# A change to a kernel

A Trainium2 kernel in raw Bass. Each change is traced through the code before it is run; then its result is given, and at the end why.

## The inputs

From the reference program:

~~~python
kernel_name = 'mk_vit_tower_postln_d2_tok_img256_r4_fbe535'
~~~

The reference program's inputs, by name, type and shape:

~~~text
x: float32 [4, 64, 56, 56]
L0_tok_W1: float32 [576, 64]
L0_tok_b1: float32 [64]
L0_tok_W2: float32 [64, 576]
L0_tok_b2: float32 [576]
L0_tok_W3: float32 [576, 64]
L0_tok_b3: float32 [64]
L0_attn_norm1_g: float32 [64]
L0_attn_norm1_b: float32 [64]
L0_attn_conv_w: float32 [64, 1, 3]
L0_attn_conv_b: float32 [64]
L0_attn_in_proj_w: float32 [256, 64]
L0_attn_ssm_conv_w: float32 [128, 1, 4]
L0_attn_ssm_conv_b: float32 [128]
L0_attn_x_proj_w: float32 [68, 128]
L0_attn_dt_proj_w: float32 [128, 4]
L0_attn_dt_proj_b: float32 [128]
L0_attn_A_log: float32 [128, 32]
L0_attn_Dp: float32 [128]
L0_attn_out_proj_w: float32 [64, 128]
L0_attn_norm2_g: float32 [64]
L0_attn_norm2_b: float32 [64]
L0_attn_mlp_w1: float32 [256, 64]
L0_attn_mlp_b1: float32 [256]
L0_attn_mlp_w2: float32 [64, 256]
L0_attn_mlp_b2: float32 [64]
L0_ffn_W1: float32 [64, 256]
L0_ffn_b1: float32 [256]
L0_ffn_Wg: float32 [256, 8]
L0_ffn_bg: float32 [8]
L0_ffn_Wd: float32 [8, 256, 64]
L0_ffn_bd: float32 [8, 64]
L1_attn_W_qkv: float32 [64, 192]
L1_attn_b_qkv: float32 [192]
L1_ffn_attention_mask: float32 [8, 1, 1, 1024]
L1_ffn_wr: float32 [64, 1]
L1_ffn_br: float32 [1]
L1_ffn_w1: float32 [64, 256]
L1_ffn_b1: float32 [256]
L1_ffn_w2: float32 [256, 64]
L1_ffn_b2: float32 [64]
~~~

## The kernel

This version passes the check below. Parts that the changes do not touch are left out, as marked.

~~~python
from contextlib import ExitStack
import concourse.bass as bass
import numpy as np
from concourse import mybir
ALU = mybir.AluOpType
ACT = mybir.ActivationFunctionType
F32 = mybir.dt.float32
BF16 = mybir.dt.bfloat16
U32 = mybir.dt.uint32
AX_X = mybir.AxisListType.X
B, C, IMG = 4, 64, 56
L = IMG * IMG
T = B * L
ROWS = 8
CH = ROWS * IMG
NJ = L // CH
PW = IMG + 2
E, N_STATE, DT_RANK = 128, 32, 4
HID = 256
N_EXP = 8
HEADS, HD = 8, 8
EPS = 1e-5
LEAD = 2
def pairs(eng):
    with eng.Fori(0, 2) as half:
        with eng.Fori(0, NJ) as j:
            yield half * NJ + j, half, j
class Done:
    def __init__(self, sem, lead=LEAD):
        self.sem, self.lead = sem, lead
    def start(self, eng):
        eng.sem_inc(self.sem, self.lead)
    def wait(self, eng, n):
        eng.wait_ge(self.sem, n + (1 + self.lead))
    def wait_free(self, eng, n, depth=None):
        eng.wait_ge(self.sem, n + (1 + self.lead - (depth or self.lead)))
class Order:
    def __init__(self, eng, sem, per_iteration):
        self.eng, self.sem, self.per = eng, sem, per_iteration
    def at(self, iteration):
        self.base, self.k = iteration * self.per, 0
# ... lines 42 to 46 left out
class Place:
    def __init__(self, nc, stage, ctx, sems):
        self.nc, self.stage, self.ctx, self.sems = nc, stage, ctx, sems
    def sb(self, name, shape, dt=F32):
        return self.ctx.enter_context(self.nc.sbuf_tensor(f"sb_{self.stage}_{name}", shape, dt))
    def bank(self, name, dt=F32):
        return self.ctx.enter_context(self.nc.psum_tensor(f"{self.stage}_{name}", [128, 512], dt))
    def sem(self, name):
        self.sems.append(self.nc.alloc_semaphore(name=f"{self.stage}_{name}"))
        return self.sems[-1]
    def done(self, name, lead=LEAD):
        return Done(self.sem(name), lead)
def pad_image(nc, sems, A):
    with ExitStack() as ctx:
        m = Place(nc, "pad", ctx, sems)
        img = m.sb("img", [128, 2, PW, PW])
        zeroed, loaded, stored = m.sem("zeroed"), m.sem("loaded"), m.sem("stored")
        block = ctx.enter_context(nc.Block())
        @block.vector
        def _(dve):
            dve.memset(img[:], 0.0).then_inc(zeroed, 1)
# ... lines 68 to 79 left out
def tokenize(nc, sems, A):
    NT, RING = 5, 4
    STEPS = B * NT
    with ExitStack() as ctx:
        m = Place(nc, "tok", ctx, sems)
        w1, w3 = m.sb("w1", [128, NT, C]), m.sb("w3", [128, NT, 128])
# ... lines 86 to 94 left out
        w_in, cleared = m.sem("w_in"), m.sem("cleared")
# ... lines 96 to 99 left out
        block = ctx.enter_context(nc.Block())
        rows = [128] * 4 + [64]
        def patch(b, k):
            src, off = (left, k * PW) if k < 3 else (right, 0 if k == 3 else 2 * PW)
# ... lines 104 to 124 left out
        def _(pe):
# ... lines 126 to 129 left out
            def hidden_layer(j, b):
                pe.wait_ge(patches_in[b], j * 64 + 64)
                hidden.wait_free(pe, j * B + b)
                for k in range(NT):
                    mm = pe.matmul(psH[b % 2][0:C, 0:CH], w1[0:rows[k], k, :], patch(b, k),
# ... lines 135 to 188 left out
        def _(dve):
            prods.start(dve)
            dve.memset(h1[C:128, :, :], 0.0).then_inc(cleared, 1)
            with dve.Fori(0, NJ) as j:
                for q in range(STEPS):
# ... lines 194 to 199 left out
                    dve.tensor_tensor(gated[0:r, q % RING, :].rearrange("c (r w) -> c r w", w=IMG), patch(b, k),
                                      gate[0:r, q % RING, :].rearrange("c (r w) -> c r w", w=IMG),
                                      ALU.mult).then_inc(prods.sem, 1)
        @block.gpsimd
        def _(pool):
            with pool.Fori(0, NJ) as j:
                for b in range(B):
                    h0_done.wait(pool, j * B + b)
                    pool.dma_start(A["h0"][:, bass.ds(b * L + j * CH, CH)], h0[:, b, :]).then_inc(h0_out[b], 16)
            for b in range(B):
# ... lines 210 to 216 stand in the diff
        eps, gb, zero = m.sb("eps", [128, 1]), m.sb("gb", [128, 2]), m.sb("zero", [C, 2])
        x, sq, y, ln, rstd, nrm = (m.sb(n, [128, UNITS, NCH]) for n in ("x", "sq", "y", "ln", "rstd", "nrm"))
        ps_cen = [m.bank(f"ps_cen{u}") for u in range(UNITS)]
        ps_var = [m.bank(f"ps_var{u}") for u in range(UNITS)]
        w_in, ready, padded = m.sem("w_in"), m.sem("ready"), m.sem("padded")
# ... lines 222 to 230 stand in the diff
            with eng.Fori(0, ITER) as k:
                for u in range(UNITS + skew):
                    yield k, u
        def columns(k, u, s, width, first):
            return bass.ds(k * (2 * NCH) + (u // 2 * NCH + (2 * s + u % 2) * width + first), NCH)
        @block.sync
        def _(sp):
            sp.dma_start(center[:], A["c_center"]).then_inc(w_in, 16)
            sp.dma_start(mean[:], A["c_mean"]).then_inc(w_in, 16)
            sp.dma_start(eps[:], A["c_eps"]).then_inc(w_in, 16)
            if affine is not None:
# ... lines 242 to 247 stand in the diff
                    sp.dma_start(x[C * s:C * s + C, u, :], A[src][:, columns(k, u, s, L, 0)]).then_inc(x_in[u], 16)
        @block.tensor
# ... lines 250 to 266 stand in the diff
                d.start(act)
            act.preload_act_table_set("natural_log_exp_and_others")
            act.wait_ge(w_in, 16 * n_w)
            for k, u in units(act, 3):
                if u < UNITS:
                    cen_mm.wait(act, k * UNITS + u)
                    var_mm.wait_free(act, k * UNITS + u)
                    act.activation(sq[:, u, :], ps_cen[u][:, 0:NCH], ACT.Square).then_inc(squares.sem, 1)
                if 2 <= u < UNITS + 2:
                    v = u - 2
                    var_mm.wait(act, k * UNITS + v)
                    rstds.wait_free(act, k * UNITS + v)
                    act.activation(ln[:, v, :], ps_var[v][:, 0:NCH], ACT.Ln, bias=eps[:]).then_inc(lns.sem, 1)
                if u >= 3:
                    v = u - 3
                    lns.wait(act, k * UNITS + v)
                    nrms.wait_free(act, k * UNITS + v)
                    act.activation(rstd[:, v, :], ln[:, v, :], ACT.Exp, scale=-0.5).then_inc(rstds.sem, 1)
        @block.vector
# ... lines 286 to 304 stand in the diff
                    dve.wait_ge(y_out[v], k * 32)
                    dve.tensor_scalar(y[:, v, :], nrm[:, v, :], gb[:, 0:1], gb[:, 1:2], ALU.mult,
                                      ALU.add).then_inc(y_done.sem, 1)
        @block.gpsimd
        def _(pool):
            if pad:
                pool.wait_ge(ready, 1)
                for b in range(B):
                    for at in (b * span, b * span + pad + L):
                        pool.dma_start(A[dst][:, at:at + pad], zero[:, 0:pad],).then_inc(padded, 16)
# ... lines 315 to 323 stand in the diff
    with ExitStack() as ctx:
        m = Place(nc, "inp", ctx, sems)
        cw, cb = m.sb("cw", [C, 3]), m.sb("cb", [C, 1])
        w_in_proj = m.sb("w_in_proj", [C, 2 * E])
        sw, sbias = m.sb("sw", [E, 4]), m.sb("sbias", [E, 1])
# ... lines 329 to 338 left out
        w_in = m.sem("w_in")
# ... lines 340 to 346 left out
        block = ctx.enter_context(nc.Block())
# ... lines 348 to 352 left out
        def _(sp):
            for t, a in weights:
                sp.dma_start(t[:], A[a]).then_inc(w_in, 16)
            with sp.Fori(0, NJ) as j:
                for b in range(B):
                    hc_done.wait_free(sp, j * B + b)
                    sp.dma_start(win[:, b, :],
                                 A["hn"][:, bass.ds(j * CH + b * (L + 4) + 1, CH + 2)]).then_inc(win_in[b], 16)
        @block.vector
        def _(dve):
# ... lines 363 to 368 left out
            order = Order(dve, dve_steps, 6 * B)
# ... lines 370 to 451 left out
        def _(pool):
            with pool.Fori(0, NJ) as j:
                for b in range(B):
                    dt_done.wait(pool, j * B + b)
                    pool.dma_start(A["mamba"][:, :, bass.ds(j * CH + b * L, CH)], res[:, b, :, :]).then_inc(out[b], 16)
            for b in range(B):
                pool.wait_ge(out[b], 16 * NJ)
def step_sizes(nc, sems, A):
    with ExitStack() as ctx:
        m = Place(nc, "dts", ctx, sems)
        NU = 4
# ... lines 463 to 465 left out
        val, rest = m.sb("val", [E, NU, 2, CH]), m.sb("rest", [E, NU, 2, CH])
        parts = m.sb("parts", [E, NU, 2, 3, CH], BF16)
        x_in = [m.sem(f"x_in{i}") for i in range(NU)]
        out = [m.sem(f"out{i}") for i in range(NU)]
        e_done, w_done, l_done, vals, firsts, rests, seconds, all_done = (
            m.done(n, NU) for n in ("e_done", "w_done", "l_done", "vals", "firsts", "rests", "seconds", "all_done"))
        act_steps, dve_steps = m.sem("act_steps"), m.sem("dve_steps")
        block = ctx.enter_context(nc.Block())
        ITER = T // CH // NU
        @block.sync
        def _(sp):
            with sp.Fori(0, ITER) as k:
                for i in range(NU):
                    cols = bass.ds(k * (NU * CH) + i * CH, CH)
                    vals.wait_free(sp, k * NU + i)
                    for t, row in ((x, DTP_ROW), (u, U_ROW)):
                        sp.dma_start(t[:, i, :], A["mamba"][:, row, cols]).then_inc(x_in[i], 16)
# ... lines 483 to 541 left out
        def _(pool):
            with pool.Fori(0, ITER) as k:
                for i in range(NU):
                    all_done.wait(pool, k * NU + i)
                    pool.dma_start(A["dt_parts"][:, :, :, bass.ds(k * (NU * CH) + i * CH, CH)].rearrange("e v i t -> e (v i) t"),
                                   parts[:, i, :, :, :].rearrange("e v i t -> e (v i) t")).then_inc(out[i], 16)
            for i in range(NU):
                pool.wait_ge(out[i], 16 * ITER)
def selective_scan(nc, sems, A):
    G = E // DT_RANK
# ... lines 552 to 561 left out
        last = m.sb("last", [128, B * G])
# ... lines 563 to 570 left out
        w_in, a_ready, cleared = m.sem("w_in"), m.sem("a_ready"), m.sem("cleared")
# ... lines 572 to 576 left out
        y_done, steps = m.done("y_done"), m.sem("steps")
        block = ctx.enter_context(nc.Block())
# ... lines 579 to 681 left out
            def store(j, b):
                y_done.wait(pool, j * B + b)
                pool.dma_start(A["yz"][:, bass.ds(j * CH + b * L, CH)], yz[:, b % 2, :]).then_inc(out[b % 2], 16)
# ... lines 685 to 701 left out
        ps = [m.bank(f"ps{p}") for p in range(2)]
        w_in = m.sem("w_in")
        x_in = [m.sem(f"x_in{p}") for p in range(2)]
        out = [m.sem(f"out{p}") for p in range(2)]
        mm, added = m.done("mm"), m.done("added")
        block = ctx.enter_context(nc.Block())
        @block.sync
        def _(sp):
            sp.dma_start(w[:], A["out_proj_w"]).then_inc(w_in, 16)
            with sp.Fori(0, T // CH // 2) as k:
                for p in range(2):
                    added.wait_free(sp, k * 2 + p)
                    for t, a in ((yz, "yz"), (h0, "h0")):
                        sp.dma_start(t[:, p, :], A[a][:, bass.ds(k * (2 * CH) + p * CH, CH)]).then_inc(x_in[p], 16)
        @block.tensor
        def _(pe):
            mm.start(pe)
            pe.wait_ge(w_in, 16)
            with pe.Fori(0, T // CH // 2) as k:
                for p in range(2):
                    pe.wait_ge(x_in[p], k * 32 + 32)
                    added.wait_free(pe, k * 2 + p)
                    pe.matmul(ps[p][0:C, 0:CH], w[:], yz[:, p, :], start=True, stop=True).then_inc(mm.sem, 1)
        @block.vector
        def _(dve):
            added.start(dve)
            with dve.Fori(0, T // CH // 2) as k:
                for p in range(2):
                    dve.wait_ge(x_in[p], k * 32 + 32)
                    dve.wait_ge(out[p], k * 16)
                    mm.wait(dve, k * 2 + p)
                    dve.tensor_tensor(h1[:, p, :], ps[p][0:C, 0:CH], h0[:, p, :], ALU.add).then_inc(added.sem, 1)
        @block.gpsimd
        def _(pool):
            with pool.Fori(0, T // CH // 2) as k:
                for p in range(2):
                    added.wait(pool, k * 2 + p)
                    pool.dma_start(A["h1"][:, bass.ds(k * (2 * CH) + p * CH, CH)], h1[:, p, :]).then_inc(out[p], 16)
            for p in range(2):
                pool.wait_ge(out[p], 16 * (T // CH // 2))
def mlp(nc, sems, A, name, src, dst, weights, func, table, adds=(), gate=None):
    U = 4
    with ExitStack() as ctx:
        m = Place(nc, name, ctx, sems)
        w1, w2 = m.sb("w1", [128, HID]), m.sb("w2", [128, 2, 128])
        b1, b2 = m.sb("b1", [128, 2]), m.sb("b2", [C, 1])
        ones = m.sb("ones", [1, 128])
# ... lines 749 to 755 left out
        w_in, filled = m.sem("w_in"), m.sem("filled")
        x_in = [m.sem(f"x_in{u}") for u in range(U)]
        out = [m.sem(f"out{u}") for u in range(U)]
        hid_mm, hidden, y_mm, y_read, y_done = (m.done(n, U) for n in ("hid_mm", "hidden", "y_mm", "y_read", "y_done"))
        gate_mm, gates, steps = m.done("gate_mm", U), m.done("gates", U), m.sem("steps")
        block = ctx.enter_context(nc.Block())
        n_in = 16 * (1 + len(adds) + (gate is not None))
        K = T // CH // U
# ... lines 764 to 855 left out
        def _(pool):
            with pool.Fori(0, K) as k:
                for u in range(U):
                    y_done.wait(pool, k * U + u)
                    pool.dma_start(A[dst][:, bass.ds(k * (U * CH) + u * CH, CH)], y2[:, u, :]).then_inc(out[u], 16)
            for u in range(U):
                pool.wait_ge(out[u], 16 * K)
def experts(nc, sems, A):
    TT, NTT, U = 112, 4, 4
    with ExitStack() as ctx:
        m = Place(nc, "moe", ctx, sems)
        w1, b1 = m.sb("w1", [C, HID]), m.sb("b1", [128, 2])
        wg, bg = m.sb("wg", [128, 2, N_EXP]), m.sb("bg", [1, N_EXP])
        wd, bd = m.sb("wd", [128, 2, N_EXP * C]), m.sb("bd", [N_EXP, C])
        ones, ident = m.sb("ones", [1, TT]), m.sb("ident", [128, 128])
# ... lines 871 to 881 left out
        w_in, filled = m.sem("w_in"), m.sem("filled")
        x_in = [m.sem(f"x_in{u}") for u in range(U)]
# ... lines 884 to 887 left out
        w_mm, w_copied, o_mm, t2_done = (m.done(n, U) for n in ("w_mm", "w_copied", "o_mm", "t2_done"))
        steps = m.sem("steps")
        block = ctx.enter_context(nc.Block())
        K = T // CH // U
# ... lines 892 to 912 left out
        def _(pe):
# ... lines 914 to 936 left out
            def products(k, c):
                n, p = k * U + c, c % 2
                for t in range(NTT):
# ... lines 940 to 942 left out
                    for i in range(2):
                        mm = pe.matmul(ps_y[s][0:TT, :], hid[:, p, i, tok], wd[:, i, :], start=i == 0, stop=i == 1)
                    mm.then_inc(y_mm.sem, 1)
            def turn_weights(k, c):
# ... lines 947 to 949 left out
                for t in range(NTT):
                    mm = pe.matmul(ps_w[0:N_EXP, TT * t:TT * t + TT], wt[:, p, t, :], ident[0:TT, 0:TT],
                                   start=True, stop=True)
                mm.then_inc(w_mm.sem, 1)
            def turn_picked(k, c):
# ... lines 955 to 958 left out
                for t in range(NTT):
                    tok = slice(TT * t, TT * t + TT)
                    pe.matmul(ps_t[0:C, tok], o[:, p, t, :], ident[0:TT, 0:TT], start=True, stop=False)
                    mm = pe.matmul(ps_t[0:C, tok], bd[:], wt_t[:, p, tok], start=False, stop=True)
# ... lines 963 to 1001 left out
        def _(dve):
# ... lines 1003 to 1006 left out
            order = Order(dve, steps, U * 9)
            def add(k, c):
# ... lines 1009 to 1012 left out
            with dve.Fori(0, K) as k:
                order.at(k)
                for c in range(U):
# ... lines 1016 to 1032 left out
                    for t in range(NTT + 1):
# ... lines 1034 to 1040 left out
                        if t:
# ... lines 1042 to 1045 left out
                            dve.reduce_sum(o[:, p, t1, :], picked[:, t1 % 2, :, :].rearrange("p e c -> p c e"),
                                           AX_X).then_inc(reduced.sem, 1)
# ... lines 1048 to 1051 left out
        def _(pool):
            with pool.Fori(0, K) as k:
                for c in range(U):
                    t2_done.wait(pool, k * U + c)
                    pool.dma_start(A["t2"][:, bass.ds(k * (U * CH) + c * CH, CH)], t2[:, c % 2, :]).then_inc(out[c % 2], 16)
            for p in range(2):
                pool.wait_ge(out[p], 16 * K * U // 2)
KT = 128
NKT = -(-L // KT)
LP = NKT * KT
PROD = 6 * HD
ROW_TOP, ROW_MAX = PROD, PROD + 1
KROWS = PROD + 3
STAIR = 1664
# ... lines 1066 to 1135 stand in the diff
            dve.wait_ge(flagged, 2)
# ... lines 1137 to 1219 stand in the diff
        self.maxima = []
        for t in range(NKT):
            keys = L
            if skip:
                keys = half if (t + 1) * KT <= half else min(L, (t + 1) * KT)
# ... lines 1225 to 1227 left out
        self.parts = max(sum(t == u for u, _, _ in self.maxima) for t in range(NKT))
        self.groups = []
        for c in range(NJ):
# ... lines 1231 to 1233 left out
        self.NM, self.NG = len(self.maxima), len(self.groups)
        self.first = [i == 0 or g[0] != self.groups[i - 1][0] for i, g in enumerate(self.groups)]
        self.last = self.first[1:] + [True]
    def order(self, attend=True, maxima=True):
        done, end, joined_at = 0, 0.95 * self.NG, None
        for i in range(self.NG + 2 if attend else 0):
            for h in range(2):
# ... lines 1241 to 1252 left out
                done = upto
# ... lines 1254 to 1264 left out
def attention(nc, sems, A):
    half, n_heads = L // 2, B * HEADS
    with ExitStack() as ctx:
# ... lines 1268 to 1273 left out
        ident_f = m.sb("ident_f", [128, 128])
        pm, mx = m.sb("pm", [128, 2, NKT, 7]), m.sb("mx", [128, 2, NKT])
        neg, parts = m.sb("neg", [NKT, 2, KT]), m.sb("parts", [NKT, 2, 2, KT], BF16)
        NP, NS, NR = 4, 2, 3
        prob = m.sb("prob", [128, NP, 2, CH])
        o4 = m.sb("o4", [128, 2, CH])
        ps_s = [ctx.enter_context(nc.psum_tensor(f"att_ps_s{i}", [128, 2, 512], F32)) for i in range(NS)]
        ps_m = [m.bank(f"ps_m{i}") for i in range(NR)]
        ps_o = m.bank("ps_o")
        w_in, filled = m.sem("w_in"), m.sem("filled")
# ... lines 1284 to 1289 left out
        joined, split, copied, steps = m.done("joined"), m.done("split"), m.done("copied"), m.sem("steps")
        block = ctx.enter_context(nc.Block())
# ... lines 1292 to 1299 left out
        def load_parts(sp, qb, kb, p, n, sem):
            row = 0
# ... lines 1302 to 1304 left out
                                 A["qk_rows"][0][bass.ds(n, 1), 3 - run].rearrange("g r t -> (g r) t")).then_inc(sem, 16)
                sp.dma_start(kb[row:row + HD * run, p, 0:L],
                             A["qk_rows"][1][bass.ds(n, 1), 0:run].rearrange("g i r t -> (g i r) t")).then_inc(sem, 16)
                row += HD * run
        def work(cut):
            NM, NG, NR1 = cut.NM, cut.NG, cut.NM + 1
# ... lines 1311 to 1326 left out
            def pe_head(pe, n, it, p, attend, maxima, load):
# ... lines 1328 to 1334 left out
                for step, i in cut.order(attend, maxima):
                    if step == "scores":
                        c, tiles, _ = cut.groups[i]
# ... lines 1338 to 1424 left out
            def pool_head(pool, n, it, p, attend, maxima, load):
                for c in range(NJ if attend else 0):
                    bank = (p * NJ + c) % 2
# ... lines 1428 to 1432 left out
        masked, full = work(Cut(True)), work(Cut(False))
# ... lines 1434 to 1452 left out
        def _(pe):
            for d in (score_mm, pv_mm, max_mm):
                d.start(pe)
            pe.wait_ge(w_in, 16 * 13)
            engine(pe, "pe")
        @block.scalar
        def _(act):
            exps.start(act)
            act.preload_act_table_set("exp_and_others")
            engine(act, "act")
        @block.vector
        def _(dve):
            for d in (max_read, joined, split, copied):
                d.start(dve)
            for t in (qb1, kb1, qb2, kb2):
                dve.memset(t[:], 0.0).then_inc(filled, 1)
            dve.memset(pm[:], -3e38).then_inc(filled, 1)
            dve.wait_ge(filled, 5)
            engine(dve, "dve")
        @block.gpsimd
        def _(pool):
            engine(pool, "pool")
            for c in range(2):
                pool.wait_ge(out[c], 64 * NJ * n_heads // 2)
def add_attention(nc, sems, A):
    R, NR = 96, HEADS * 4 * (HD + 1) // 96
    with ExitStack() as ctx:
# ... lines 1480 to 1482 left out
        ln, rec, y, t3 = (m.sb(n, [C, B, CH]) for n in ("ln", "rec", "y", "t3"))
        ps = [m.bank(f"ps{b}") for b in range(B)]
        w_in = m.sem("w_in")
        x_in = [m.sem(f"x_in{b}") for b in range(B)]
        out = [m.sem(f"out{b}") for b in range(B)]
        mm, lns, recs, quots, added = (m.done(n, B) for n in ("mm", "lns", "recs", "quots", "added"))
        block = ctx.enter_context(nc.Block())
        @block.sync
        def _(sp):
            sp.dma_start(pick[:], A["c_pick"]).then_inc(w_in, 16)
            with sp.Fori(0, NJ) as j:
                for b in range(B):
                    added.wait_free(sp, j * B + b)
                    rows = A["att"][b * HEADS * 4:b * HEADS * 4 + HEADS * 4].rearrange("n r t -> (n r) t")
                    for i in range(NR):
                        sp.dma_start(o[:, b, i, :], rows[R * i:R * i + R, bass.ds(j * CH, CH)]).then_inc(x_in[b], 16)
                    sp.dma_start(x[:, b, :], A["a2"][:, bass.ds(j * CH + b * L, CH)]).then_inc(x_in[b], 16)
        @block.tensor
        def _(pe):
            mm.start(pe)
            pe.wait_ge(w_in, 16)
            with pe.Fori(0, NJ) as j:
                for b in range(B):
                    pe.wait_ge(x_in[b], j * 64 + 64)
                    quots.wait_free(pe, j * B + b)
                    for i in range(NR):
                        mult = pe.matmul(ps[b][:, 0:CH], pick[:, i, :], o[:, b, i, :], start=i == 0, stop=i == NR - 1)
                    mult.then_inc(mm.sem, 1)
        @block.scalar
        def _(act):
# ... lines 1513 to 1515 left out
            with act.Fori(0, NJ) as j:
                for i in range(B + 1):
# ... lines 1518 to 1521 left out
                    if i >= 1:
                        lns.wait(act, j * B + (i - 1))
# ... lines 1524 to 1526 left out
        def _(dve):
            quots.start(dve)
            added.start(dve)
            with dve.Fori(0, NJ) as j:
                for i in range(B + 1):
                    if i < B:
                        recs.wait(dve, j * B + i)
                        added.wait_free(dve, j * B + i)
                        dve.tensor_tensor(y[:, i, :], ps[i][0:C, 0:CH], rec[:, i, :], ALU.mult).then_inc(quots.sem, 1)
                    if i >= 1:
# ... lines 1537 to 1539 left out
                        dve.tensor_tensor(t3[:, b, :], y[:, b, :], x[:, b, :], ALU.add).then_inc(added.sem, 1)
        @block.gpsimd
        def _(pool):
            with pool.Fori(0, NJ) as j:
                for b in range(B):
                    added.wait(pool, j * B + b)
# ... lines 1546 to 1597 stand in the diff
    with ExitStack() as ctx:
        m = Place(nc, "pick", ctx, sems)
        w, hit = m.sb("w", [128, W]), m.sb("hit", [128, W])
        group, before = m.sb("group", [128, 128]), m.sb("before", [128, 128])
        key, bit = m.sb("key", [128, 1], U32), m.sb("bit", [128, 1], U32)
# ... lines 1603 to 1608 left out
        ps, ps2 = m.bank("ps"), m.bank("ps2")
        w_in, counted, summed, steps, done, out = (m.sem("w_in"), m.sem("counted"), m.sem("summed"),
                                                   m.sem("steps"), m.sem("done"), m.sem("out"))
        block = ctx.enter_context(nc.Block())
        BITS = 32
        @block.sync
        def _(sp):
            sp.dma_start(w[:], A["w"].rearrange("a (p c) -> (a p) c", c=W)).then_inc(w_in, 16)
            sp.dma_start(group[:], A["c_group"]).then_inc(w_in, 16)
            sp.dma_start(before[:], A["c_before"]).then_inc(w_in, 16)
            sp.dma_start(bit[:], A["c_top_bit"]).then_inc(w_in, 16)
            sp.wait_ge(done, 1)
            sp.dma_start(A["ws"].rearrange("a (p c) -> (a p) c", c=W), ws[:]).then_inc(out, 16)
            sp.wait_ge(out, 16)
        @block.tensor
        def _(pe):
            pe.wait_ge(w_in, 64)
            with pe.Fori(0, BITS) as i:
                pe.wait_ge(counted, i + 1)
                pe.matmul(ps[:, 0:1], group[:], count[:], start=True, stop=True).then_inc(summed, 1)
            pe.wait_ge(counted, BITS + 1)
            pe.matmul(ps[:, 0:1], group[:], n_above[:], start=True, stop=True)
            pe.matmul(ps2[:, 0:1], before[:], n_equal[:], start=True, stop=True).then_inc(summed, 1)
        @block.vector
        def _(dve):
# ... lines 1634 to 1658 left out
            last = edge[:].bitcast(F32)
# ... lines 1660 to 1669 left out
            dve.tensor_tensor(ws[:], take[:], w[:], ALU.mult).then_inc(done, 1)
def build(nc, A):
    def run(stage, *args, **kwargs):
        sems = []
        stage(nc, sems, A, *args, **kwargs)
        nc.clear_and_free_semaphores(sems)
        nc.all_engine_barrier()
    run(pad_image)
    run(tokenize)
    run(layer_norm, "ln1", "h0", "hn", ("norm1_g", "norm1_b"), 2)
    run(in_projection)
    run(step_sizes)
    run(selective_scan)
    run(out_projection)
    run(layer_norm, "ln2", "h1", "m2", ("norm2_g", "norm2_b"))
    run(mlp, "mlp0", "m2", "t1", ("mlp_w1", "mlp_b1", "mlp_w2", "mlp_b2"),
        ACT.Gelu, "gelu_and_others", adds=("h0", "h1"))
# ... lines 1687 to 1698 stand in the diff
    run(layer_norm, "ln6", "t4", "out")
def constants(bf16):
    blocks = np.kron(np.eye(2), np.ones((C, C)) / C)
    m = np.arange(128)
    sel, ysel = np.zeros((96, 8, 128)), np.zeros((128, 8, 32))
    for r in range(8):
        for part in range(3):
            sel[part * 32 + 4 * r + m // 32, r, m] = 1
        ysel[m, r, 4 * r + m // 32] = 1
    x, q = np.arange(2 * STAIR + CH)[None, :] - STAIR, m[:, None]
# ... lines 1709 to 1734 left out
def program(nc, arrays):
    A = {n: nc.dram_tensor(f"in_{n}", a.shape, mybir.dt.from_np(a.dtype), kind="ExternalInput").ap()
         for n, a in arrays.items()}
    A["out"] = nc.dram_tensor("out_0_dram", (C, T), F32, kind="ExternalOutput").ap()
    for n, shape in SCRATCH.items():
        A[n] = nc.dram_tensor(f"mid_{n}", shape, F32).ap()
    A["dt_parts"] = nc.dram_tensor("mid_dt_parts", (E, 2, 3, T), BF16).ap()
    A["qk_rows"] = [nc.dram_tensor(f"mid_{n}_rows", (B * HEADS, 3, HD, L), BF16).ap() for n in "qk"]
    A["masks_vanish"] = nc.dram_tensor("mid_masks_vanish", (1, 1), I32).ap()
    build(nc, A)
def layouts(v):
# ... lines 1746 to 1750 left out
    def row(a):
        return a.reshape(1, -1)
    def wide(a, rows, cols):
        return np.pad(a, ((0, rows), (0, cols)))
# ... lines 1755 to 1757 left out
    ffn = lambda n: v["L1_ffn_" + n]
    xp, qkv, bqkv = att("x_proj_w"), v["L1_attn_W_qkv"], v["L1_attn_b_qkv"]
    out = {
        "x": v["x"], "tok_W1": by_tap(tok("W1")), "tok_b1": col(tok("b1")),
        "tok_W2": wide(by_tap(tok("W2").T).T, C, C), "tok_b2": by_tap(col(tok("b2"))),
        "tok_W3": np.pad(by_tap(tok("W3")), ((0, 0), (0, C))), "tok_b3": col(tok("b3")),
        "norm1_g": col(att("norm1_g")), "norm1_b": col(att("norm1_b")), "norm2_g": col(att("norm2_g")),
        "norm2_b": col(att("norm2_b")), "conv_w": att("conv_w").reshape(C, 3), "conv_b": col(att("conv_b")),
        "in_proj_w": att("in_proj_w").T, "ssm_conv_w": att("ssm_conv_w").reshape(E, 4),
        "ssm_conv_b": col(att("ssm_conv_b")), "xp_dt": xp[:DT_RANK].T,
        "xp_b": np.tile(xp[DT_RANK:DT_RANK + N_STATE].T, (1, 4)), "xp_c": np.tile(xp[DT_RANK + N_STATE:].T, (1, 4)),
        "dt_proj_w": att("dt_proj_w").T, "dt_proj_b": col(att("dt_proj_b")),
        "A_log": att("A_log").reshape(E // 4, 128).T, "Dp": col(att("Dp")), "out_proj_w": att("out_proj_w").T,
        "mlp_w1": wide(att("mlp_w1").T, C, 0), "mlp_b1": col(att("mlp_b1")), "mlp_w2": wide(att("mlp_w2").T, 0, C),
# ... lines 1772 to 1778 stand in the diff
def kernel(**inputs):
    import numpy as _np
    import concourse.bacc as _bacc
    from ml_dtypes import bfloat16 as _bf16
# ... lines 1783 to 1789 left out
~~~

## The check

Each version is built for the chip and then run in the instruction-level simulator with its race detector on. The run must end, and the outputs must be finite and agree with the reference within bounds. A version can fail by a data race, a semaphore race, a deadlock, NaN or inf, wrong values, a read of memory that it has not written, or a refusal by the build. The simulator fills memory that was never written with NaN and refuses most reads of bytes that still belong to an earlier tile. The race detector takes semaphore waits and drains, with what follows from them, as order. Queue order serves between TensorE's matmuls and transposes, except in the row-tile case below; on another engine it does not order a compute instruction's write after an earlier compute instruction's read, whatever the distance. It also counts as data races, when nothing orders them, two engines on one PSUM bank and 32-partition quadrant, reads included; two matmuls from different row tiles of one tiling mode into one bank and quadrant; and two Pool instructions in which different Q7 cores both read or both write the same 16 partitions, the cores being counted from each operand's start partition. A wait on an engine's compute instruction covers its earlier compute instructions. Most reads of SBUF or PSUM bytes last written under another tensor's name are refused, padding included.

## Change 1, to the kernel above

~~~diff
--- before.py
+++ after.py
@@ -210,7 +210,7 @@
                 pool.wait_ge(h0_out[b], 16 * NJ)
 NCH = 392
 UNITS = 4
-def layer_norm(nc, sems, A, name, src, dst, affine=None, pad=0):
+def layer_norm(nc, sems, A, name, src, dst, affine=None, pad=0, router=False):
     with ExitStack() as ctx:
         m = Place(nc, name, ctx, sems)
         center, mean = m.sb("center", [128, 128]), m.sb("mean", [128, 128])
@@ -222,9 +222,12 @@
         x_in = [m.sem(f"x_in{u}") for u in range(UNITS)]
         y_out = [m.sem(f"y_out{u}") for u in range(UNITS)]
         cen_mm, var_mm, squares, lns = (m.done(n, UNITS) for n in ("cen_mm", "var_mm", "squares", "lns"))
+        wr, br, w_row = m.sb("wr", [128, 128]), m.sb("br", [2, 1]), m.sb("w_row", [2, UNITS, NCH])
+        w_mm, w_read = m.done("w_mm", UNITS), m.done("w_read", UNITS)
+        w_out = [m.sem(f"w_out{u}") for u in range(UNITS)] if router else None
         rstds, nrms, y_done = (m.done(n, UNITS) for n in ("rstds", "nrms", "y_done"))
         block = ctx.enter_context(nc.Block())
-        n_w = 3 if affine is None else 7
+        n_w = 3 + (0 if affine is None else 4) + (2 if router else 0)
         span = L + 2 * pad
         ITER = L // NCH // 2
         def units(eng, skew=0):
@@ -242,6 +245,9 @@
                 for i, a in enumerate(affine):
                     for s in range(2):
                         sp.dma_start(gb[C * s:C * s + C, i:i + 1], A[a]).then_inc(w_in, 16)
+            if router:
+                sp.dma_start(wr[:], A["wr"]).then_inc(w_in, 16)
+                sp.dma_start(br[:], A["br"]).then_inc(w_in, 16)
             for k, u in units(sp):
                 cen_mm.wait_free(sp, k * UNITS + u)
                 for s in range(2):
@@ -250,17 +256,23 @@
         def _(pe):
             cen_mm.start(pe)
             var_mm.start(pe)
+            w_mm.start(pe)
             pe.wait_ge(w_in, 16 * n_w)
-            for k, u in units(pe, 2):
+            for k, u in units(pe, 4 if router else 2):
                 if u < UNITS:
                     pe.wait_ge(x_in[u], k * 32 + 32)
                     nrms.wait_free(pe, k * UNITS + u)
                     pe.matmul(ps_cen[u][:, 0:NCH], center[:], x[:, u, :], start=True, stop=True).then_inc(cen_mm.sem, 1)
-                if u >= 2:
+                if 2 <= u < UNITS + 2:
                     v = u - 2
                     squares.wait(pe, k * UNITS + v)
-                    lns.wait_free(pe, k * UNITS + v)
+                    (w_read if router else lns).wait_free(pe, k * UNITS + v)
                     pe.matmul(ps_var[v][:, 0:NCH], mean[:], sq[:, v, :], start=True, stop=True).then_inc(var_mm.sem, 1)
+                if router and u >= 4:
+                    v = u - 4
+                    lns.wait(pe, k * UNITS + v)
+                    nrms.wait(pe, k * UNITS + v)
+                    pe.matmul(ps_var[v][:, 0:NCH], wr[:], y[:, v, :], start=True, stop=True).then_inc(w_mm.sem, 1)
         @block.scalar
         def _(act):
             for d in (squares, lns, rstds):
@@ -286,19 +298,27 @@
         def _(dve):
             nrms.start(dve)
             y_done.start(dve)
+            w_read.start(dve)
             if pad:
                 dve.memset(zero[:], 0.0).then_inc(ready, 1)
             dve.wait_ge(w_in, 16 * n_w)
-            for k, u in units(dve, 1):
+            for k, u in units(dve, 2 if router else 1):
                 if u < UNITS:
                     squares.wait(dve, k * UNITS + u)
                     rstds.wait(dve, k * UNITS + u)
                     out = nrm if affine is not None else y
                     if affine is None:
                         dve.wait_ge(y_out[u], k * 32)
+                        if router:
+                            w_mm.wait_free(dve, k * UNITS + u)
                     else:
                         y_done.wait_free(dve, k * UNITS + u)
                     dve.tensor_tensor(out[:, u, :], ps_cen[u][:, 0:NCH], rstd[:, u, :], ALU.mult).then_inc(nrms.sem, 1)
+                if u >= 2 and router:
+                    v = u - 2
+                    w_mm.wait(dve, k * UNITS + v)
+                    dve.wait_ge(w_out[v], k * 32)
+                    dve.tensor_scalar(w_row[:, v, :], ps_var[v][0:2, 0:NCH], br[:], None, ALU.add).then_inc(w_read.sem, 1)
                 if u >= 1 and affine is not None:
                     v = u - 1
                     nrms.wait(dve, k * UNITS + v)
@@ -315,9 +335,16 @@
                 pool.wait_ge(padded, 16 * 2 * B)
             for k, u in units(pool):
                 (nrms if affine is None else y_done).wait(pool, k * UNITS + u)
+                if router:
+                    w_read.wait(pool, k * UNITS + u)
                 for s in range(2):
                     pool.dma_start(A[dst][:, columns(k, u, s, span, pad)], y[C * s:C * s + C, u, :]).then_inc(y_out[u], 16)
+                if router:
+                    for s in range(2):
+                        pool.dma_start(A["w"][:, columns(k, u, s, L, 0)], w_row[s:s + 1, u, :]).then_inc(w_out[u], 16)
             for u in range(UNITS):
+                if router:
+                    pool.wait_ge(w_out[u], 32 * ITER)
                 pool.wait_ge(y_out[u], 32 * ITER)
 U_ROW, B_ROW, C_ROW, SZ_ROW, DTP_ROW = range(5)
 def in_projection(nc, sems, A):
@@ -1066,70 +1093,120 @@
 SCALE = HD ** -0.5
 MAX_SCORE = 400.0
 I32 = mybir.dt.int32
-def qkv_parts(nc, sems, A):
+def qkv(nc, sems, A):
+    groups = [range(g, min(g + 4, NKT)) for g in range(0, NKT, 4)]
+    last_rows = L - (NKT - 1) * KT
+    assert len(groups) == NJ
     with ExitStack() as ctx:
         m = Place(nc, "qk", ctx, sems)
         w, b, sc = m.sb("w", [C, 2 * C]), m.sb("b", [2 * C, 1]), m.sb("sc", [2 * C, 1])
-        x = m.sb("x", [C, 2, CH])
+        wv, bv, ones = m.sb("wv", [C, C]), m.sb("bv", [1, C]), m.sb("ones", [1, KT])
+        x = m.sb("x", [C, 2, LP])
         qk, rest = m.sb("qk", [2 * C, 2, CH]), m.sb("rest", [2 * C, 2, CH])
         parts = m.sb("parts", [2 * C, 2, 3, CH], BF16)
-        ps = [m.bank(f"ps{p}") for p in range(2)]
-        w_in, steps = m.sem("w_in"), m.sem("steps")
-        x_in = [m.sem(f"x_in{p}") for p in range(2)]
-        out = [m.sem(f"out{p}") for p in range(2)]
-        mm, read, split = m.done("mm"), m.done("read"), m.done("split")
+        v = m.sb("v", [128, 2, HEADS, NKT, 32])
+        ps, ps_v = [m.bank(f"ps{p}") for p in range(2)], [m.bank(f"ps_v{p}") for p in range(2)]
         ident_f, now, peak = m.sb("ident", [128, 128]), m.sb("now", [128, 2]), m.sb("peak", [128, 1])
         both, flag = m.sb("both", [1, 2]), m.sb("flag", [1, 1], I32)
         ps_peak = m.bank("ps_peak")
+        w_in, steps, filled, v_out = m.sem("w_in"), m.sem("steps"), m.sem("filled"), m.sem("v_out")
+        x_in = [m.sem(f"x_in{p}") for p in range(2)]
+        q_out, k_out = [m.sem(f"q_out{p}") for p in range(2)], [m.sem(f"k_out{p}") for p in range(2)]
+        mm, read, split, v_mm, v_read = (m.done(n, 2 * NJ) for n in ("mm", "read", "split", "v_mm", "v_read"))
         peaks, turned, flagged, stored = m.sem("peaks"), m.sem("turned"), m.sem("flagged"), m.sem("stored")
         block = ctx.enter_context(nc.Block())
-        K = T // CH // 2
+        def all_steps(eng, half):
+            for p in range(2):
+                for i in range(NJ):
+                    yield half * (2 * NJ) + (p * NJ + i), p, i, (p * NJ + i) % 2
+        def store(eng, s, half, p, i, par, sem):
+            for part in range(3):
+                eng.dma_start(A["qk_rows"][s][bass.ds((half * 2 + p) * HEADS, HEADS), part, :, i * CH:i * CH + CH],
+                              parts[C * s:C * s + C, par, part, :]).then_inc(sem[par], 16)
         @block.sync
         def _(sp):
-            for t, a in ((w, "W_qk"), (b, "b_qk"), (sc, "c_qscale"), (ident_f, "c_ident")):
+            for t, a in ((w, "W_qk"), (b, "b_qk"), (sc, "c_qscale"), (ident_f, "c_ident"), (wv, "W_v"), (bv, "b_v")):
                 sp.dma_start(t[:], A[a]).then_inc(w_in, 16)
-            for k, half, j in pairs(sp):
+            sp.wait_ge(filled, 2)
+            with sp.Fori(0, B // 2) as half:
                 for p in range(2):
-                    mm.wait_free(sp, k * 2 + p)
-                    sp.dma_start(x[:, p, :], A["a2"][:, bass.ds((half * 2 + p) * L + j * CH, CH)]).then_inc(x_in[p], 16)
+                    v_mm.wait_free(sp, half * (2 * NJ) + (p * NJ + NJ - 1), 2 * NJ)
+                    sp.dma_start(x[:, p, 0:L], A["a2"][:, bass.ds((half * 2 + p) * L, L)]).then_inc(x_in[p], 16)
+                for n, p, i, par in all_steps(sp, half):
+                    split.wait(sp, n)
+                    store(sp, 1, half, p, i, par, k_out)
+                    if i < NJ - 1:
+                        continue
+                    v_read.wait(sp, n)
+                    sp.dma_start(A["vals"][bass.ds((half * 2 + p) * HEADS, HEADS)].rearrange("h p n -> p h n"),
+                                 v[:, p, :, :, :].rearrange("p h t d -> p h (t d)")).then_inc(v_out, 16)
             sp.wait_ge(flagged, 4)
             sp.dma_start(A["masks_vanish"], flag[:]).then_inc(stored, 16)
             sp.wait_ge(stored, 16)
+            sp.wait_ge(v_out, 16 * B)
+            for par in range(2):
+                sp.wait_ge(k_out[par], 48 * B * NJ // 2)
         @block.tensor
         def _(pe):
             mm.start(pe)
-            pe.wait_ge(w_in, 64)
-            for k, half, j in pairs(pe):
-                for p in range(2):
-                    pe.wait_ge(x_in[p], k * 16 + 16)
-                    read.wait_free(pe, k * 2 + p)
-                    pe.matmul(ps[p][:, 0:CH], w[:], x[:, p, :], start=True, stop=True).then_inc(mm.sem, 1)
-            pe.wait_ge(peaks, T // CH + 1)
+            v_mm.start(pe)
+            pe.wait_ge(w_in, 96)
+            pe.wait_ge(filled, 4)
+            with pe.Fori(0, B // 2) as half:
+                for n, p, i, par in all_steps(pe, half):
+                    if i == 0:
+                        pe.wait_ge(x_in[p], half * 16 + 16)
+                    read.wait_free(pe, n, 2)
+                    pe.matmul(ps[par][:, 0:CH], w[:], x[:, p, i * CH:i * CH + CH], start=True,
+                              stop=True).then_inc(mm.sem, 1)
+                    v_read.wait_free(pe, n, 2)
+                    for g, t in enumerate(groups[i]):
+                        dst = ps_v[par][:, C * g:C * g + C]
+                        pe.matmul(dst, x[:, p, KT * t:KT * t + KT], wv[:], start=True, stop=False)
+                        last = pe.matmul(dst, ones[:], bv[:], start=False, stop=True)
+                    last.then_inc(v_mm.sem, 1)
+            pe.wait_ge(peaks, B * NJ + 1)
             pe.matmul(ps_peak[0:1, 0:2 * C], peak[:], ident_f[:], start=True, stop=True).then_inc(turned, 1)
         @block.vector
         def _(dve):
-            read.start(dve)
-            split.start(dve)
+            for d in (read, split, v_read):
+                d.start(dve)
+            dve.memset(x[:, :, L:LP], 0.0).then_inc(filled, 2)
+            dve.memset(v[:], 0.0).then_inc(filled, 1)
+            dve.memset(ones[:], 1.0).then_inc(filled, 1)
             dve.memset(peak[:], 0.0).then_inc(peaks, 1)
-            dve.wait_ge(w_in, 64)
-            order = Order(dve, steps, 8)
-            for k, half, j in pairs(dve):
-                order.at(k)
-                for p in range(2):
-                    n = k * 2 + p
+            dve.wait_ge(filled, 4)
+            for p in range(2):
+                dve.memset(v[:, p, :, 0:NKT - 1, HD:HD + 1], 1.0)
+                dve.memset(v[0:last_rows, p, :, NKT - 1:NKT, HD:HD + 1], 1.0)
+            dve.wait_ge(w_in, 96)
+            order = Order(dve, steps, 4 * 2 * NJ)
+            with dve.Fori(0, B // 2) as half:
+                order.at(half)
+                for n, p, i, par in all_steps(dve, half):
                     mm.wait(dve, n)
-                    dve.tensor_scalar(qk[:, p, :], ps[p][:, 0:CH], b[:], sc[:], ALU.add, ALU.mult).then_inc(read.sem, 1)
-                    dve.wait_ge(out[p], k * 96)
+                    dve.tensor_scalar(qk[:, par, :], ps[par][:, 0:CH], b[:], sc[:], ALU.add, ALU.mult).then_inc(read.sem, 1)
+                    for s in (q_out, k_out):
+                        dve.wait_ge(s[par], (half * NJ + (p * NJ + i) // 2) * 48)
                     read.wait(dve, n)
-                    order(dve.tensor_copy(parts[:, p, 0, :], qk[:, p, :]))
-                    order(dve.tensor_tensor(rest[:, p, :], qk[:, p, :], parts[:, p, 0, :], ALU.subtract))
-                    order(dve.tensor_copy(parts[:, p, 1, :], rest[:, p, :]))
-                    dve.tensor_tensor(parts[:, p, 2, :], rest[:, p, :], parts[:, p, 1, :],
+                    order(dve.tensor_copy(parts[:, par, 0, :], qk[:, par, :]))
+                    order(dve.tensor_tensor(rest[:, par, :], qk[:, par, :], parts[:, par, 0, :], ALU.subtract))
+                    order(dve.tensor_copy(parts[:, par, 1, :], rest[:, par, :]))
+                    dve.tensor_tensor(parts[:, par, 2, :], rest[:, par, :], parts[:, par, 1, :],
                                       ALU.subtract).then_inc(split.sem, 1)
                     dve.wait_ge(peaks, n + 1)
-                    order(dve.tensor_reduce(now[:, p:p + 1], qk[:, p, :], AX_X, ALU.max,
+                    order(dve.tensor_reduce(now[:, par:par + 1], qk[:, par, :], AX_X, ALU.max,
                                             apply_absolute_value=True))
-                    dve.tensor_tensor(peak[:], peak[:], now[:, p:p + 1], ALU.max).then_inc(peaks, 1)
+                    dve.tensor_tensor(peak[:], peak[:], now[:, par:par + 1], ALU.max).then_inc(peaks, 1)
+                    v_mm.wait(dve, n)
+                    if i == 0:
+                        dve.wait_ge(v_out, half * 32)
+                    tiles = groups[i]
+                    full = [t for t in tiles if t < NKT - 1]
+                    rows, nt = (128, len(full)) if full else (last_rows, 1)
+                    dve.tensor_copy(v[0:rows, p, :, tiles[0]:tiles[0] + nt, 0:HD],
+                                    ps_v[par][0:rows, 0:C * nt].rearrange("p (t h d) -> p h t d", h=HEADS,
+                                                                          d=HD)).then_inc(v_read.sem, 1)
             dve.wait_ge(turned, 1)
             dve.tensor_reduce(both[:, 0:1], ps_peak[0:1, 0:C], AX_X, ALU.max).then_inc(flagged, 1)
             dve.tensor_reduce(both[:, 1:2], ps_peak[0:1, C:2 * C], AX_X, ALU.max).then_inc(flagged, 1)
@@ -1137,83 +1214,14 @@
             dve.tensor_tensor(both[:, 0:1], both[:, 0:1], both[:, 1:2], ALU.mult).then_inc(flagged, 1)
             dve.wait_ge(flagged, 3)
             dve.tensor_scalar(flag[:], both[:, 0:1], MAX_SCORE / HD, None, ALU.is_le).then_inc(flagged, 1)
-        @block.gpsimd
-        def _(pool):
-            for k, half, j in pairs(pool):
-                for p in range(2):
-                    split.wait(pool, k * 2 + p)
-                    for s in range(2):
-                        for i in range(3):
-                            pool.dma_start(A["qk_rows"][s][bass.ds((half * 2 + p) * HEADS, HEADS), i, :,
-                                                           bass.ds(j * CH, CH)],
-                                           parts[C * s:C * s + C, p, i, :]).then_inc(out[p], 16)
-            for p in range(2):
-                pool.wait_ge(out[p], 96 * K)
-def values(nc, sems, A):
-    with ExitStack() as ctx:
-        m = Place(nc, "val", ctx, sems)
-        w, bv, ones = m.sb("w", [C, C]), m.sb("bv", [1, C]), m.sb("ones", [1, KT])
-        x = m.sb("x", [C, 2, LP])
-        v = m.sb("v", [128, HEADS, NKT, 32])
-        ps = [m.bank(f"ps{i}") for i in range(2)]
-        w_in, out, filled = m.sem("w_in"), m.sem("out"), m.sem("filled")
-        x_in = [m.sem(f"x_in{p}") for p in range(2)]
-        mm, read = m.done("mm"), m.done("read")
-        block = ctx.enter_context(nc.Block())
-        groups = [range(g, min(g + 4, NKT)) for g in range(0, NKT, 4)]
-        NG = len(groups)
-        last_rows = L - (NKT - 1) * KT
-        @block.sync
-        def _(sp):
-            sp.dma_start(w[:], A["W_v"]).then_inc(w_in, 16)
-            sp.dma_start(bv[:], A["b_v"]).then_inc(w_in, 16)
-            sp.wait_ge(filled, 2)
-            for b in range(B):
-                if b >= 2:
-                    mm.wait(sp, (b - 1) * NG - 1)
-                sp.dma_start(x[:, b % 2, 0:L], A["a2"][:, b * L:b * L + L]).then_inc(x_in[b % 2], 16)
-        @block.tensor
-        def _(pe):
-            mm.start(pe)
-            pe.wait_ge(w_in, 32)
-            pe.wait_ge(filled, 4)
-            for b in range(B):
-                pe.wait_ge(x_in[b % 2], 16 * (b // 2 + 1))
-                for g, tiles in enumerate(groups):
-                    read.wait_free(pe, b * NG + g)
-                    bank = ps[(b * NG + g) % 2]
-                    for i, t in enumerate(tiles):
-                        pe.matmul(bank[:, C * i:C * i + C], x[:, b % 2, KT * t:KT * t + KT], w[:],
-                                  start=True, stop=False)
-                        last = pe.matmul(bank[:, C * i:C * i + C], ones[:], bv[:], start=False, stop=True)
-                    last.then_inc(mm.sem, 1)
-        @block.vector
-        def _(dve):
-            read.start(dve)
-            dve.memset(x[:, :, L:LP], 0.0).then_inc(filled, 2)
-            dve.memset(v[:], 0.0).then_inc(filled, 1)
-            dve.memset(ones[:], 1.0).then_inc(filled, 1)
-            dve.wait_ge(filled, 4)
-            dve.memset(v[:, :, 0:NKT - 1, HD:HD + 1], 1.0)
-            dve.memset(v[0:last_rows, :, NKT - 1:NKT, HD:HD + 1], 1.0)
-            for b in range(B):
-                if b:
-                    dve.wait_ge(out, 16 * b)
-                for g, tiles in enumerate(groups):
-                    mm.wait(dve, b * NG + g)
-                    bank = ps[(b * NG + g) % 2]
-                    full = [t for t in tiles if t < NKT - 1]
-                    rows, n = (128, len(full)) if full else (last_rows, 1)
-                    dve.tensor_copy(v[0:rows, :, tiles[0]:tiles[0] + n, 0:HD],
-                                    bank[0:rows, 0:C * n].rearrange("p (t h d) -> p h t d", h=HEADS,
-                                                                    d=HD)).then_inc(read.sem, 1)
-        @block.gpsimd
-        def _(pool):
-            for b in range(B):
-                read.wait(pool, b * NG + NG - 1)
-                pool.dma_start(A["vals"][b * HEADS:b * HEADS + HEADS].rearrange("h p n -> p h n"),
-                               v[:].rearrange("p h t d -> p h (t d)")).then_inc(out, 16)
-            pool.wait_ge(out, 16 * B)
+        @block.scalar
+        def _(act):
+            with act.Fori(0, B // 2) as half:
+                for n, p, i, par in all_steps(act, half):
+                    split.wait(act, n)
+                    store(act, 0, half, p, i, par, q_out)
+            for par in range(2):
+                act.wait_ge(q_out[par], 48 * B * NJ // 2)
 class Cut:
     def __init__(self, skip):
         half = L // 2
@@ -1546,52 +1554,6 @@
                     pool.dma_start(A["t3"][:, bass.ds(j * CH + b * L, CH)], t3[:, b, :]).then_inc(out[b], 16)
             for b in range(B):
                 pool.wait_ge(out[b], 16 * NJ)
-def route(nc, sems, A):
-    with ExitStack() as ctx:
-        m = Place(nc, "rout", ctx, sems)
-        wr, br = m.sb("wr", [C, 128]), m.sb("br", [1, 1])
-        x, w = m.sb("x", [C, 2, CH]), m.sb("w", [1, 2, CH])
-        ps = [m.bank(f"ps{p}") for p in range(2)]
-        w_in = m.sem("w_in")
-        x_in = [m.sem(f"x_in{p}") for p in range(2)]
-        out = [m.sem(f"out{p}") for p in range(2)]
-        mm, added = m.done("mm"), m.done("added")
-        block = ctx.enter_context(nc.Block())
-        K = T // CH // 2
-        @block.sync
-        def _(sp):
-            for t, a in ((wr, "wr"), (br, "br")):
-                sp.dma_start(t[:], A[a]).then_inc(w_in, 16)
-            with sp.Fori(0, K) as k:
-                for p in range(2):
-                    mm.wait_free(sp, k * 2 + p)
-                    sp.dma_start(x[:, p, :], A["a3"][:, bass.ds(k * (2 * CH) + p * CH, CH)]).then_inc(x_in[p], 16)
-        @block.tensor
-        def _(pe):
-            mm.start(pe)
-            pe.wait_ge(w_in, 32)
-            with pe.Fori(0, K) as k:
-                for p in range(2):
-                    pe.wait_ge(x_in[p], k * 16 + 16)
-                    added.wait_free(pe, k * 2 + p)
-                    pe.matmul(ps[p][:, 0:CH], wr[:], x[:, p, :], start=True, stop=True).then_inc(mm.sem, 1)
-        @block.vector
-        def _(dve):
-            added.start(dve)
-            dve.wait_ge(w_in, 32)
-            with dve.Fori(0, K) as k:
-                for p in range(2):
-                    mm.wait(dve, k * 2 + p)
-                    dve.wait_ge(out[p], k * 16)
-                    dve.tensor_scalar(w[:, p, :], ps[p][0:1, 0:CH], br[:], None, ALU.add).then_inc(added.sem, 1)
-        @block.gpsimd
-        def _(pool):
-            with pool.Fori(0, K) as k:
-                for p in range(2):
-                    added.wait(pool, k * 2 + p)
-                    pool.dma_start(A["w"][:, bass.ds(k * (2 * CH) + p * CH, CH)], w[:, p, :]).then_inc(out[p], 16)
-            for p in range(2):
-                pool.wait_ge(out[p], 16 * K)
 N_SEL = L // 2 - 1
 def pick_tokens(nc, sems, A):
     W = L // 32
@@ -1687,12 +1649,10 @@
     run(layer_norm, "ln3", "t1", "a1")
     run(experts)
     run(layer_norm, "ln4", "t2", "a2")
-    run(qkv_parts)
-    run(values)
+    run(qkv)
     run(attention)
     run(add_attention)
-    run(layer_norm, "ln5", "t3", "a3")
-    run(route)
+    run(layer_norm, "ln5", "t3", "a3", router=True)
     run(pick_tokens)
     run(mlp, "mlp1", "a3", "t4", ("ffn_w1", "ffn_b1", "ffn_w2", "ffn_b2"),
         ACT.Gelu_apprx_tanh, "gelu_apprx_tanh_and_others", gate="ws")
@@ -1772,7 +1732,8 @@
         "mlp_b2": col(att("mlp_b2")), "moe_W1": moe("W1"), "moe_b1": col(moe("b1")), "moe_Wg": moe("Wg"),
         "moe_bg": row(moe("bg")), "moe_Wd": moe("Wd").transpose(1, 0, 2).reshape(HID, N_EXP * C),
         "moe_bd": moe("bd"), "W_qk": qkv[:, :2 * C], "b_qk": col(bqkv[:2 * C]), "W_v": qkv[:, 2 * C:],
-        "b_v": row(bqkv[2 * C:]), "wr": np.pad(ffn("wr"), ((0, 0), (0, 127))), "br": row(ffn("br")), "ffn_w1": wide(ffn("w1"), C, 0),
+        "b_v": row(bqkv[2 * C:]), "wr": np.concatenate([wide(ffn("wr"), 0, 127), wide(np.roll(wide(ffn("wr"), 0, 1), 1, axis=1), 0, 126)]),
+        "br": np.tile(row(ffn("br")), (2, 1)), "ffn_w1": wide(ffn("w1"), C, 0),
         "ffn_b1": col(ffn("b1")), "ffn_w2": wide(ffn("w2"), 0, C), "ffn_b2": col(ffn("b2")),
     }
     return {k: np.ascontiguousarray(a) for k, a in out.items()}
~~~

### Trace

1. Hunks in order.
 - `layer_norm` gains `router`, tiles `wr`, `br`, `w_row`, semaphores `w_mm`, `w_read` and, for the router, `w_out`. `n_w` becomes 5 for ln5.
 - SP loads `wr` and `br`. PE gains a third matmul into `ps_var[v]`, with skew 4.
 - DVE gains `w_mm.wait_free`, a `tensor_scalar` into `w_row`, and skew 2. Pool stores `w_row` to `A["w"]`.
 - `qkv_parts` and `values` merge into `qkv`: whole-image `x`, banks `ps`, `ps_v`, `ps_peak`, stores split between SP and ACT, and `v` doubled over `p`.
 - `route` is removed, the run list is shortened, and host arrays `wr` and `br` are reshaped.

2. Router weights. `wide(wr,0,127)` is 64x128 with the weight in column 0. The second block pads to two columns, rolls to `[0, w]`, and pads by 126, giving the weight in column 1. Stacked it is [128,128], matching the tile. `np.tile(row(br),(2,1))` is [2,1]. So output partition 0 sums y rows 0..63 and partition 1 sums rows 64..127. Two DMAs of 16 added to 3 agree with `n_w = 5`.

3. Do the `w` columns land properly? `columns(k,u,s,L,0)` is k*784 + (u//2)*392 + (2s+u%2)*3136, the same as the source of `x[C*s:...]`. With ITER = 4, the last trip k=3, u=3, s=1 covers 2352+392+9408 = 12152 to 12543. T is 12544, so coverage is exact.

4. `ps_var[v]` now has two lives. PE writes var, ACT reads it in Ln, PE overwrites it after `lns.wait`, DVE reads it after `w_mm.wait`, and the next var waits `w_read.wait_free`. For k=1, v=0 that wait needs 4+1+4-4 = 5, meaning four from the start plus w_read 0. The dropped `lns.wait_free` follows, since w_read 0 comes after w_mm 0, which comes after lns 0. The bank is never shared by two engines unordered.

5. `y[:, u, :]` is read by the w matmul and by the pool store. DVE rewrites it after `y_out[u] >= k*32` and `w_mm.wait_free(k*UNITS+u)`; for k=1, u=0 the latter is 5, so w_mm 0 is done. PE reads it after `nrms.wait`. `w_row[:, v, :]` is rewritten after `w_out[v] >= k*32`, and both DMAs of the slot add 32. Pool sends only after `w_read.wait`, so the counts cannot mix.

6. Can the router stage lock? PE order within a trip: cen0, cen1, cen2+var0, cen3+var1, var2+w0, var3+w1, w2, w3. DVE order: n0, n1, n2+r0, n3+r1, r2, r3.
 - n2 needs rstd2, hence var2, which PE issues before w0. r0 needs w0, which needs only lns0 and nrms0.
 - n3 needs var3, issued right after w0. w3 needs nrms3, which follows r0.
 - ACT's rstd0 sits behind sq3 and ln1, both served by PE by u=3. rstd1 sits behind ln2, after var2, ahead of w1. rstd2 sits behind ln3, after var3, ahead of w2.
 - At k=1, var0 needs r0 of k=0, already past. Pool's waits on w_read block only Pool's own stores, those of that slot and those behind it, and DVE issues r0 to r3 of a trip before it waits for that trip's stores in the next. There is no cycle.

7. Without `router`, PE skew is 2, the condition `2 <= u < UNITS + 2` is the old one, and `lns.wait_free` is kept. The extra starts touch unused semaphores. PSUM stays at 8 banks, and SBUF grows by about 7 KiB from roughly 40 KiB.

8. `qkv` sizes. NKT = 25, LP = 3200, seven groups, `last_rows` = 64, NJ = 7, so the assert holds. Per partition `x` is 25600 bytes, `v` 51200, `qk` and `rest` 3584 each, and `parts` 5376; far below the limit. Five banks are used.

9. Loads of `x`. SP waits `v_mm.wait_free(half*14 + p*7 + 6, 14)`, threshold half*14 + p*7 + 7. For half 0 that is 7 and 14, met by the start of 14. For half 1, p=0 needs 21, meaning v_mm steps 0..6 done; p=1 needs 28, all of half 0. The step's mm matmul precedes its v matmuls on PE, so both readers of `x` are covered. PE waits `x_in[p] >= half*16+16` at i=0. The pad 3136..3199 is zeroed by DVE and PE waits `filled >= 4`.

10. Banks. `read.wait_free(n, 2)` and `v_read.wait_free(n, 2)` each require step n-2. Since 14 is even, `par` is n's parity, so the slots match. Each `ps_v` column block finishes its start/stop pair before the next start clears the bank's bits, and nothing open is lost. Four tiles fill 256 columns.

11. DVE store waits. For step (half,p,i) the threshold is (half*7 + (p*7+i)//2)*48. At n=0 and n=1 it is 0; at n=7 it is 3*48, and odd steps 1, 3, 5 precede it; at n=27 it is 13*48, the thirteen earlier odd steps. Waiting both `q_out` and `k_out` covers both halves of `parts`. It also proves split n-2 done, which orders the rewrite of `rest[:, par, :]` after its last read. Final totals are 14*48 = 672 = 48*28//2.

12. Is `qk[:, par, :]` rewritten after its reads? The copy, the subtraction and the reduce at n-2 all pass through `order`, whose body is left out. What the printed lines show is four calls per step and 56 per half, equal to `4 * 2 * NJ`. Moreover the peak update after the reduce increments `peaks`, and step n-1 executed `dve.wait_ge(peaks, n)`, which step n-2's update reaches (1 + (n-1)). So those reads are ordered from printed lines.

13. `peaks`: 1 + 28 = 29, and PE waits `B * NJ + 1` = 29. `now[:, par]` is reused after the peaks wait.

14. `v`. The ones columns are written after `filled >= 4`, in index 8, disjoint from the copies at 0..7. SP stores after `v_read.wait(n)` on step 6 or 13, which also covers the earlier memsets. Half 1 writes wait `v_out >= 32`, both half 0 stores. At half 1, p=1, the 32 was already proved at p=0. Step 6 of a pass uses rows 0:64 and one tile, keeping the padding at zero.

15. Could SP and DVE lock? SP pauses at step 6 for v_read 6; DVE step 6 needs k stores of step 4 and v_mm 6, both free. DVE step 7 needs the step 5 stores, issued before. At half 1 SP has already seen v_read 13, so v_mm 13 is finished and its loads go. In its loop ACT waits only on split.

16. Stores by SP and ACT. The stores are plain, with no cast and no accumulation, so HWDGE is allowed; the Trainium skill's "DMA: Bandwidth & Descriptors" reserves casts and accumulation for GpSimd and gives plain transfers to SP and ACT. A q store has 64 rows of 896 bytes, and a `vals` store 1024 runs of 3200 bytes, far under 65,535 descriptors per engine. SBUF partitions are in dim 0. SP and ACT wait all their output semaphores before the stage ends.

17. Weighing. No fault appeared. The riskiest new access is the w matmul overwriting `ps_var[v]`, closed by `lns.wait(pe, k * UNITS + v)` and `w_read ... wait_free`. Next is the reload of `x`, closed by the depth-14 `v_mm.wait_free`. The remaining doubt is the builder's handling of the longer unrolled loops. The forecast is a pass.

Verdict before the run: it passes the check (chance of passing: 87 in 100).

### Result

The version passed the check.

## Why change 1 passed

A near version read memory that it had not written, or went out of bounds:

~~~text
RuntimeError: Attempt to read data for sbuf tensor sb_ln1_wr (id: 30) accessed memory that's potentially conflicting with
  - sb_tok_gated (line 51, 
~~~

From that version to this one (the hunks that bear on the fault; 5 others are left out):

~~~diff
--- before.py
+++ after.py
@@ -269,5 +269,5 @@
                     (w_read if router else lns).wait_free(pe, k * UNITS + v)
                     pe.matmul(ps_var[v][:, 0:NCH], mean[:], sq[:, v, :], start=True, stop=True).then_inc(var_mm.sem, 1)
-                if u >= 4:
+                if router and u >= 4:
                     v = u - 4
                     lns.wait(pe, k * UNITS + v)
~~~

The change could most easily have broken in the layer norms that do not route. `wr` is allocated in every `layer_norm`, but the load `sp.dma_start(wr[:], A["wr"])` stands under `if router:`, which only ln5 sets. The PE loop `units(pe, 4 if router else 2)` still gives u = 4 and 5 in the others, because UNITS + 2 = 6. The line `if router and u >= 4:` is what keeps those two trips from multiplying with `wr`.

The near version had `if u >= 4:`. In ln1, at k = 0 and u = 4, it passes the waits on `lns` and `nrms` for v = 0. It then issues `pe.matmul(ps_var[v][:, 0:NCH], wr[:], y[:, v, :], ...)`. No instruction of ln1 has written `wr`, and its bytes were last written under an earlier stage's name. The message names exactly that pair, `sb_ln1_wr` against `sb_tok_gated`. The deciding rule is the check's: most reads of SBUF or PSUM bytes last written under another tensor's name are refused, and this matmul's read of `wr` is one of them.

In ln5 the same matmul is sound. PE waits `16 * n_w` = 80, which includes the `wr` load, and `lns.wait` and `nrms.wait` order the reuse of `ps_var[v]` and the read of `y`. The near version also differed in five hunks that are not printed. The message does not name them, and no run isolates them.

On a chip. No chip run of this version is shown, and a pass in the simulator leaves that open.

The trace in hindsight. The forecast was right. Steps 4 to 6 close the new matmul in ln5, and steps 8 to 16 close `qkv`. Step 7 covers the layer norms without `router` but checks only the PE skew, the var condition, the kept wait, the starts and the PSUM and SBUF sizes. It never quotes `if router and u >= 4:`, although u does reach 4 and 5 there with `wr` unloaded, so the place where the near version failed went unexamined. Step 12 notes that the body of `order` is left out. It orders the reads of `qk` from printed lines, but the chain from `parts` to `rest` still rests on that body. The pass settles for the simulator that doubt and step 17's doubt about the builder and the unrolled loops.

To carry over. When an optional stage is added to a shared function whose buffer is allocated always but loaded only under a flag, run the unflagged loop to its last skewed trip and check that every read of that buffer carries the same flag.
